# The Pool engine's wait-carrying scratch operation between superblocks of embedding gathers, in the pipelined DLRM/CIN tower kernel

A Trainium2 kernel in raw Bass, reviewed for correctness before it was run.

## The reference

~~~python
import numpy as np
import jax
import jax.numpy as jnp
def _softmax(x, axis=-1):
    return jax.nn.softmax(x, axis=axis)
def _gelu(x):
    return jax.nn.gelu(x, approximate=True)
def _silu(x):
    return jax.nn.silu(x)
def _sigmoid(x):
    return jax.nn.sigmoid(x)
def _layernorm(x, axis=-1, eps=1e-05):
    m = jnp.mean(x, axis=axis, keepdims=True)
    v = jnp.var(x, axis=axis, keepdims=True)
    return (x - m) / jnp.sqrt(v + eps)
def _scatter_add(tgt, idx, src, axis=0):
    return tgt.at[idx].add(src)
def _segment_sum(src, seg, n):
    return jax.ops.segment_sum(src, seg, n)
kernel_name = 'mk_dlrm_tower_d1_rec_r8_c3a659'
def setup_inputs(seed: int=0):
    np.random.seed(seed)
    _w = jnp.asarray
    def _rec_inputs():
        import jax
        import jax.numpy as jnp
        _tk = jax.random.key(seed)
        dense_ctx = jax.random.normal(jax.random.fold_in(_tk, 190), (2048, 16), jnp.float32)
        ids = jnp.stack([jax.random.randint(jax.random.fold_in(_tk, 200 + f), (2048,), 0, v, jnp.int32) for f, v in enumerate([1000, 1250, 12500, 12500, 125000, 125000, 1000, 1000, 1000, 125000, 125000, 1250, 1000, 12500, 1250, 1250, 12500, 1000, 1250, 125000, 1250, 1000, 125000, 1000, 125000, 1000, 1250, 1000, 1250, 1250, 1000, 12500, 125000, 1250, 125000, 1250, 1250, 1000, 1250])], axis=1)
        tbl_0 = 0.05 * jax.random.normal(jax.random.fold_in(_tk, 500 + 0), (1000, 16), jnp.float32)
        tbl_1 = 0.05 * jax.random.normal(jax.random.fold_in(_tk, 500 + 1), (1250, 16), jnp.float32)
        tbl_2 = 0.05 * jax.random.normal(jax.random.fold_in(_tk, 500 + 2), (12500, 16), jnp.float32)
        tbl_3 = 0.05 * jax.random.normal(jax.random.fold_in(_tk, 500 + 3), (12500, 16), jnp.float32)
        tbl_4 = 0.05 * jax.random.normal(jax.random.fold_in(_tk, 500 + 4), (125000, 16), jnp.float32)
        tbl_5 = 0.05 * jax.random.normal(jax.random.fold_in(_tk, 500 + 5), (125000, 16), jnp.float32)
        tbl_6 = 0.05 * jax.random.normal(jax.random.fold_in(_tk, 500 + 6), (1000, 16), jnp.float32)
        tbl_7 = 0.05 * jax.random.normal(jax.random.fold_in(_tk, 500 + 7), (1000, 16), jnp.float32)
        tbl_8 = 0.05 * jax.random.normal(jax.random.fold_in(_tk, 500 + 8), (1000, 16), jnp.float32)
        tbl_9 = 0.05 * jax.random.normal(jax.random.fold_in(_tk, 500 + 9), (125000, 16), jnp.float32)
        tbl_10 = 0.05 * jax.random.normal(jax.random.fold_in(_tk, 500 + 10), (125000, 16), jnp.float32)
        tbl_11 = 0.05 * jax.random.normal(jax.random.fold_in(_tk, 500 + 11), (1250, 16), jnp.float32)
        tbl_12 = 0.05 * jax.random.normal(jax.random.fold_in(_tk, 500 + 12), (1000, 16), jnp.float32)
        tbl_13 = 0.05 * jax.random.normal(jax.random.fold_in(_tk, 500 + 13), (12500, 16), jnp.float32)
        tbl_14 = 0.05 * jax.random.normal(jax.random.fold_in(_tk, 500 + 14), (1250, 16), jnp.float32)
        tbl_15 = 0.05 * jax.random.normal(jax.random.fold_in(_tk, 500 + 15), (1250, 16), jnp.float32)
        tbl_16 = 0.05 * jax.random.normal(jax.random.fold_in(_tk, 500 + 16), (12500, 16), jnp.float32)
        tbl_17 = 0.05 * jax.random.normal(jax.random.fold_in(_tk, 500 + 17), (1000, 16), jnp.float32)
        tbl_18 = 0.05 * jax.random.normal(jax.random.fold_in(_tk, 500 + 18), (1250, 16), jnp.float32)
        tbl_19 = 0.05 * jax.random.normal(jax.random.fold_in(_tk, 500 + 19), (125000, 16), jnp.float32)
        tbl_20 = 0.05 * jax.random.normal(jax.random.fold_in(_tk, 500 + 20), (1250, 16), jnp.float32)
        tbl_21 = 0.05 * jax.random.normal(jax.random.fold_in(_tk, 500 + 21), (1000, 16), jnp.float32)
        tbl_22 = 0.05 * jax.random.normal(jax.random.fold_in(_tk, 500 + 22), (125000, 16), jnp.float32)
        tbl_23 = 0.05 * jax.random.normal(jax.random.fold_in(_tk, 500 + 23), (1000, 16), jnp.float32)
        tbl_24 = 0.05 * jax.random.normal(jax.random.fold_in(_tk, 500 + 24), (125000, 16), jnp.float32)
        tbl_25 = 0.05 * jax.random.normal(jax.random.fold_in(_tk, 500 + 25), (1000, 16), jnp.float32)
        tbl_26 = 0.05 * jax.random.normal(jax.random.fold_in(_tk, 500 + 26), (1250, 16), jnp.float32)
        tbl_27 = 0.05 * jax.random.normal(jax.random.fold_in(_tk, 500 + 27), (1000, 16), jnp.float32)
        tbl_28 = 0.05 * jax.random.normal(jax.random.fold_in(_tk, 500 + 28), (1250, 16), jnp.float32)
        tbl_29 = 0.05 * jax.random.normal(jax.random.fold_in(_tk, 500 + 29), (1250, 16), jnp.float32)
        tbl_30 = 0.05 * jax.random.normal(jax.random.fold_in(_tk, 500 + 30), (1000, 16), jnp.float32)
        tbl_31 = 0.05 * jax.random.normal(jax.random.fold_in(_tk, 500 + 31), (12500, 16), jnp.float32)
        tbl_32 = 0.05 * jax.random.normal(jax.random.fold_in(_tk, 500 + 32), (125000, 16), jnp.float32)
        tbl_33 = 0.05 * jax.random.normal(jax.random.fold_in(_tk, 500 + 33), (1250, 16), jnp.float32)
        tbl_34 = 0.05 * jax.random.normal(jax.random.fold_in(_tk, 500 + 34), (125000, 16), jnp.float32)
        tbl_35 = 0.05 * jax.random.normal(jax.random.fold_in(_tk, 500 + 35), (1250, 16), jnp.float32)
        tbl_36 = 0.05 * jax.random.normal(jax.random.fold_in(_tk, 500 + 36), (1250, 16), jnp.float32)
        tbl_37 = 0.05 * jax.random.normal(jax.random.fold_in(_tk, 500 + 37), (1000, 16), jnp.float32)
        tbl_38 = 0.05 * jax.random.normal(jax.random.fold_in(_tk, 500 + 38), (1250, 16), jnp.float32)
        _rk = jax.random.fold_in(_tk, 7)
        W_top1 = 0.0606339 * jax.random.normal(jax.random.fold_in(_tk, 801), (272, 512), jnp.float32)
        W_top2 = 0.0441942 * jax.random.normal(jax.random.fold_in(_tk, 802), (512, 256), jnp.float32)
        W_top3 = 0.0625 * jax.random.normal(jax.random.fold_in(_tk, 803), (256, 1), jnp.float32)
        b_top1 = jnp.zeros((512,), jnp.float32)
        b_top2 = jnp.zeros((256,), jnp.float32)
        return (dense_ctx, ids, tbl_0, tbl_1, tbl_2, tbl_3, tbl_4, tbl_5, tbl_6, tbl_7, tbl_8, tbl_9, tbl_10, tbl_11, tbl_12, tbl_13, tbl_14, tbl_15, tbl_16, tbl_17, tbl_18, tbl_19, tbl_20, tbl_21, tbl_22, tbl_23, tbl_24, tbl_25, tbl_26, tbl_27, tbl_28, tbl_29, tbl_30, tbl_31, tbl_32, tbl_33, tbl_34, tbl_35, tbl_36, tbl_37, tbl_38, W_top1, b_top1, W_top2, b_top2, W_top3)
    dense_ctx, ids, tbl_0, tbl_1, tbl_2, tbl_3, tbl_4, tbl_5, tbl_6, tbl_7, tbl_8, tbl_9, tbl_10, tbl_11, tbl_12, tbl_13, tbl_14, tbl_15, tbl_16, tbl_17, tbl_18, tbl_19, tbl_20, tbl_21, tbl_22, tbl_23, tbl_24, tbl_25, tbl_26, tbl_27, tbl_28, tbl_29, tbl_30, tbl_31, tbl_32, tbl_33, tbl_34, tbl_35, tbl_36, tbl_37, tbl_38, W_top1, b_top1, W_top2, b_top2, W_top3 = _rec_inputs()
    def _L0_rec_setup():
        import jax, jax.numpy as jnp
        import numpy as np
        B, M0, D = (256, 39, 16)
        CIN_SIZE = [128, 128]
        def _cin(inputs, weights):
            X0 = inputs
            Xi = inputs
            res = []
            for W in weights:
                mi = Xi.shape[1]
                z = jnp.einsum('bmd,bnd->bdmn', X0, Xi)
                z = z.reshape(z.shape[0], z.shape[1], M0 * mi)
                Xi = jnp.einsum('bdp,po->bod', z, W)
                res.append(Xi)
            res = jnp.concatenate(res, axis=1)
            return jnp.sum(res, axis=-1)
        key = jax.random.key(seed)
        k1, k2, k3 = jax.random.split(key, 3)
        inputs = jax.random.normal(k1, (B, M0, D), dtype=jnp.float32)
        W0 = jax.random.normal(k2, (M0 * M0, CIN_SIZE[0]), dtype=jnp.float32) * 0.05
        W1 = jax.random.normal(k3, (M0 * CIN_SIZE[0], CIN_SIZE[1]), dtype=jnp.float32) * 0.05
        return {'inputs': inputs, 'W0': W0, 'W1': W1}
    _L0_rec_all = _L0_rec_setup()
    _L0_rec_in = {k: v for k, v in _L0_rec_all.items() if k in ('W0', 'W1')}
    del _L0_rec_all
    return {'dense_ctx': dense_ctx, 'ids': ids, 'tbl_0': tbl_0, 'tbl_1': tbl_1, 'tbl_2': tbl_2, 'tbl_3': tbl_3, 'tbl_4': tbl_4, 'tbl_5': tbl_5, 'tbl_6': tbl_6, 'tbl_7': tbl_7, 'tbl_8': tbl_8, 'tbl_9': tbl_9, 'tbl_10': tbl_10, 'tbl_11': tbl_11, 'tbl_12': tbl_12, 'tbl_13': tbl_13, 'tbl_14': tbl_14, 'tbl_15': tbl_15, 'tbl_16': tbl_16, 'tbl_17': tbl_17, 'tbl_18': tbl_18, 'tbl_19': tbl_19, 'tbl_20': tbl_20, 'tbl_21': tbl_21, 'tbl_22': tbl_22, 'tbl_23': tbl_23, 'tbl_24': tbl_24, 'tbl_25': tbl_25, 'tbl_26': tbl_26, 'tbl_27': tbl_27, 'tbl_28': tbl_28, 'tbl_29': tbl_29, 'tbl_30': tbl_30, 'tbl_31': tbl_31, 'tbl_32': tbl_32, 'tbl_33': tbl_33, 'tbl_34': tbl_34, 'tbl_35': tbl_35, 'tbl_36': tbl_36, 'tbl_37': tbl_37, 'tbl_38': tbl_38, 'W_top1': W_top1, 'b_top1': b_top1, 'W_top2': W_top2, 'b_top2': b_top2, 'W_top3': W_top3, 'L0_rec_W0': _L0_rec_in['W0'], 'L0_rec_W1': _L0_rec_in['W1']}
def reference(dense_ctx, ids, tbl_0, tbl_1, tbl_2, tbl_3, tbl_4, tbl_5, tbl_6, tbl_7, tbl_8, tbl_9, tbl_10, tbl_11, tbl_12, tbl_13, tbl_14, tbl_15, tbl_16, tbl_17, tbl_18, tbl_19, tbl_20, tbl_21, tbl_22, tbl_23, tbl_24, tbl_25, tbl_26, tbl_27, tbl_28, tbl_29, tbl_30, tbl_31, tbl_32, tbl_33, tbl_34, tbl_35, tbl_36, tbl_37, tbl_38, W_top1, b_top1, W_top2, b_top2, W_top3, L0_rec_W0, L0_rec_W1):
    import jax
    import jax.numpy as jnp
    def _L0_rec_ref(inputs, W0, W1):
        import jax, jax.numpy as jnp
        import numpy as np
        B, M0, D = (256, 39, 16)
        CIN_SIZE = [128, 128]
        def _cin(inputs, weights):
            X0 = inputs
            Xi = inputs
            res = []
            for W in weights:
                mi = Xi.shape[1]
                z = jnp.einsum('bmd,bnd->bdmn', X0, Xi)
                z = z.reshape(z.shape[0], z.shape[1], M0 * mi)
                Xi = jnp.einsum('bdp,po->bod', z, W)
                res.append(Xi)
            res = jnp.concatenate(res, axis=1)
            return jnp.sum(res, axis=-1)
        return _cin(inputs, [W0, W1])
    e = jnp.stack([tbl_0[ids[:, 0]], tbl_1[ids[:, 1]], tbl_2[ids[:, 2]], tbl_3[ids[:, 3]], tbl_4[ids[:, 4]], tbl_5[ids[:, 5]], tbl_6[ids[:, 6]], tbl_7[ids[:, 7]], tbl_8[ids[:, 8]], tbl_9[ids[:, 9]], tbl_10[ids[:, 10]], tbl_11[ids[:, 11]], tbl_12[ids[:, 12]], tbl_13[ids[:, 13]], tbl_14[ids[:, 14]], tbl_15[ids[:, 15]], tbl_16[ids[:, 16]], tbl_17[ids[:, 17]], tbl_18[ids[:, 18]], tbl_19[ids[:, 19]], tbl_20[ids[:, 20]], tbl_21[ids[:, 21]], tbl_22[ids[:, 22]], tbl_23[ids[:, 23]], tbl_24[ids[:, 24]], tbl_25[ids[:, 25]], tbl_26[ids[:, 26]], tbl_27[ids[:, 27]], tbl_28[ids[:, 28]], tbl_29[ids[:, 29]], tbl_30[ids[:, 30]], tbl_31[ids[:, 31]], tbl_32[ids[:, 32]], tbl_33[ids[:, 33]], tbl_34[ids[:, 34]], tbl_35[ids[:, 35]], tbl_36[ids[:, 36]], tbl_37[ids[:, 37]], tbl_38[ids[:, 38]]], axis=1)
    z = _L0_rec_ref(e, L0_rec_W0, L0_rec_W1)
    z = z.reshape(z.shape[0], -1)
    h = jnp.concatenate([z, dense_ctx], axis=1)
    h = jnp.maximum(h @ W_top1 + b_top1, 0.0)
    h = jnp.maximum(h @ W_top2 + b_top2, 0.0)
    y = h @ W_top3
    return y
_drawn_inputs = setup_inputs
def setup_inputs(seed=0):
    import zlib
    import numpy as np
    out = dict(_drawn_inputs(seed))
    spreads = {'b_top1': (0.0, 0.1), 'b_top2': (0.0, 0.1)}
    factors = {'tbl_0': 4.73,
     'tbl_1': 5.096,
     'tbl_2': 4.778,
     'tbl_3': 4.89,
     'tbl_4': 5.072,
     'tbl_5': 5.033,
     'tbl_6': 4.721,
     'tbl_7': 4.87,
     'tbl_8': 4.947,
     'tbl_9': 4.482,
     'tbl_10': 5.142,
     'tbl_11': 4.948,
     'tbl_12': 4.611,
     'tbl_13': 4.404,
     'tbl_14': 4.701,
     'tbl_15': 4.867,
     'tbl_16': 5.071,
     'tbl_17': 4.909,
     'tbl_18': 5.043,
     'tbl_19': 5.257,
     'tbl_20': 4.966,
     'tbl_21': 4.949,
     'tbl_22': 4.85,
     'tbl_23': 4.776,
     'tbl_24': 4.554,
     'tbl_25': 4.54,
     'tbl_26': 5.05,
     'tbl_27': 5.105,
     'tbl_28': 4.838,
     'tbl_29': 4.625,
     'tbl_30': 5.026,
     'tbl_31': 4.465,
     'tbl_32': 4.956,
     'tbl_33': 4.819,
     'tbl_34': 4.756,
     'tbl_35': 4.885,
     'tbl_36': 4.896,
     'tbl_37': 4.903,
     'tbl_38': 5.258,
     'L0_rec_W1': 5.119}
    for name, (base, spread) in spreads.items():
        noise = np.random.default_rng([zlib.crc32(name.encode()), seed]).standard_normal(out[name].shape)
        drawn = base * np.exp(spread * noise) if base else spread * noise
        out[name] = jnp.asarray(drawn.astype(out[name].dtype))
    for name, factor in factors.items():
        out[name] = (out[name] * factor).astype(out[name].dtype)
    return out
~~~

## The kernel before

This version failed with a data race:

~~~text
RaceCondition: Single-core race (core 0)
READ(waited) without proper synchronization with prior op WRITE(waited) which is Pool instruction #87, but this READ is only synchronized with Pool instructions through #7.
Prior Instruction I-635 :  PL TensorTensor wait:S[idx_ready]>=2 out=[dt.float32@waited_set:[[1, 1], [1, 1]]] in=[dt.float32@waited_set:[[1, 1], [1, 1]], dt.float32@waited_set:[[1, 1], [1, 1]]] op=AluOpType.add 
Current Instruction I-891 :  PL TensorTensor wait:S[rest_done]>=R[Pool_tmp_888] out=[dt.float32@waited_set:[[1, 1], [1, 1]]] in=[dt.float32@waited_set:[[1, 1], [1, 1]], dt.float32@waited_set:[[1, 1], [1, 1]]] op=AluOpType.add 
~~~

~~~python
import numpy as np
import concourse.bass as bass
from concourse import mybir
from contextlib import ExitStack
F32, BF16, I32 = mybir.dt.float32, mybir.dt.bfloat16, mybir.dt.int32
ACT, ALU = mybir.ActivationFunctionType, mybir.AluOpType
BATCH, FIELDS, DIM = 2048, 39, 16
OUT = 128
DENSE, HID1, HID2 = 16, 512, 256
P = 128
TILE = 128
SUPER = 256
CHUNK = 32
COLS = CHUNK * DIM
N_SUPER = BATCH // SUPER
CHUNKS = SUPER // CHUNK
TILE_CHUNKS = TILE // CHUNK
PARTS = 3
ROWS = PARTS * FIELDS
ROTATIONS = ((0, 1, 6, 31, 0), (0, 2, 12, 23, 13), (0, 3, 7, 22))
SLOTS = 5
SLOT_DMAS = [16 * sum(u < len(r) for r in ROTATIONS) for u in range(SLOTS)]
SLOT_PAIRS = ((0, 1), (0, 2), (1, 2), (0, 3), (1, 3), (2, 3), (0, 4))
GROUPS = len(SLOT_PAIRS)
LAST_ROWS = 2 * FIELDS
SUBS = COLS // P
SUB_SAMPLES = P // DIM
MOMENTS = FIELDS + 1
TURN = DIM // 2
Z_BUFS = 4
GATHERED = FIELDS * 16
def split_chunk(k, start):
    return k % TILE_CHUNKS == (2 if start and k < TILE_CHUNKS else 1)
def shared_uses(k, start, last):
    at = k % TILE_CHUNKS
    if start and k < TILE_CHUNKS:
        uses = {2: [(0, "base"), (2, "diag")], 3: [(0, "turn0"), (2, "turn1"), (4, "base"), (5, "diag")]}.get(at)
    else:
        uses = {2: [(0, "base"), (2, "diag"), (4, "turn0"), (6, "turn1")], 3: [(1, "base"), (3, "diag")]}.get(at)
    uses = uses or [(0, "base"), (2, "diag")]
    if last and k == CHUNKS - 1:
        uses = [u for u in uses if u[1] != "base"]
    if last and k >= TILE_CHUNKS:
        uses = [u for u in uses if "turn" not in u[1]]
    return uses
def group_rows(g):
    return ROWS if g < GROUPS - 1 else LAST_ROWS
def tower(nc, dense_t, ids, tables, pair_w, w1, w_top1a, w_top1b, b_top1, w_top2, b_top2, w_top3,
          select_const, ident_const, mask_const, out):
    ctx = ExitStack()
    with ctx:
        def sb(name, shape, dt=F32):
            return ctx.enter_context(nc.sbuf_tensor(name, shape, dt))
        def sem(name):
            return ctx.enter_context(nc.semaphore(name))
        pair_raw = sb("pair_raw", [ROWS, GROUPS, 2, OUT])
        w0_sb = sb("w0_sb", [ROWS, GROUPS, OUT])
        w1_sb = sb("w1_sb", [OUT, FIELDS, OUT])
        top1a_sb = sb("top1a_sb", [P, 2, HID1])
        top1b_sb = sb("top1b_sb", [DENSE, HID1])
        top2_sb = sb("top2_sb", [P, HID1 // P, HID2])
        top3_sb = sb("top3_sb", [P, HID2 // P])
        bias1_sb = sb("bias1_sb", [P, HID1 // P])
        bias2_sb = sb("bias2_sb", [P, HID2 // P])
        dense_sb = sb("dense_sb", [DENSE, BATCH])
        select_raw = sb("select_raw", [ROWS, ROWS])
        select_sb = sb("select_sb", [ROWS, ROWS], BF16)
        ident_raw = sb("ident_raw", [P, P])
        ident_sb = sb("ident_sb", [P, P], BF16)
        mask_sb = sb("mask_sb", [P, SUB_SAMPLES])
        ids_sb = sb("ids_sb", [P, 2 * N_SUPER + 2, FIELDS], I32)
        idx_sb = sb("idx_sb", [P, 2, 2, FIELDS], I32)
        emb = sb("emb", [P, 2, 2, FIELDS * DIM])
        rest = sb("rest", [P, FIELDS * DIM])
        parts = sb("parts", [P, PARTS, FIELDS * DIM], BF16)
        cols = sb("cols", [ROWS, 2, TILE * DIM], BF16)
        slots = sb("slots", [ROWS, 2, SLOTS, COLS])
        pairs = sb("pairs", [ROWS, Z_BUFS, COLS])
        x1_sb = sb("x1_sb", [P, 2, SUBS * OUT])
        diag = sb("diag", [P, 2, SUBS, SUB_SAMPLES, MOMENTS])
        moments = sb("moments", [OUT, MOMENTS, SUPER])
        res_sb = sb("res_sb", [P, 2, SUPER])
        hid1_sb = sb("hid1_sb", [P, HID1 // P, SUPER])
        hid2_sb = sb("hid2_sb", [P, HID2 // P, SUPER])
        y_sb = sb("y_sb", [1, SUPER])
        waited = sb("waited", [1, 1])
        x1_ps = [ctx.enter_context(nc.psum_tensor(f"x1_ps{i}", [P, SUBS * OUT], F32)) for i in range(2)]
        mom_ps = [ctx.enter_context(nc.psum_tensor(f"mom_ps{i}", [P, 512], F32)) for i in range(2)]
        misc_ps = ctx.enter_context(nc.psum_tensor("misc_ps", [P, 512], F32))
        top_ps = ctx.enter_context(nc.psum_tensor("top_ps", [P, 2, SUPER], F32))
        turn_ps = misc_ps[:, :].bitcast(BF16).rearrange("p (d b) -> p d b", b=TILE)
        MOM = SUB_SAMPLES * MOMENTS
        ids_loaded, idx_ready = sem("ids_loaded"), sem("idx_ready")
        gathered = [sem(f"gathered{t}") for t in range(2)]
        sel_loaded, pair_loaded, w1_loaded, top_loaded = (
            sem("sel_loaded"), sem("pair_loaded"), sem("w1_loaded"), sem("top_loaded"))
        waited_ready = sem("waited_ready")
        const_ready, ones_ready, w0_ready = sem("const_ready"), sem("ones_ready"), sem("w0_ready")
        high_done, rest_done, middle_done, split_done = (
            sem("high_done"), sem("rest_done"), sem("middle_done"), sem("split_done"))
        turned, cols_done = sem("turned"), sem("cols_done")
        base_sel, base_done = sem("base_sel"), sem("base_done")
        slot_loaded = [[sem(f"slot_loaded{b}_{u}") for u in range(SLOTS)] for b in range(2)]
        pairs_done, pairs_used = sem("pairs_done"), sem("pairs_used")
        x1_done = sem("x1_done")
        diag_sel, diag_done = sem("diag_sel"), sem("diag_done")
        mom_sum, mom_done = sem("mom_sum"), sem("mom_done")
        cin2_sum, res_done = sem("cin2_sum"), sem("res_done")
        hid1_sum, hid1_done = sem("hid1_sum"), sem("hid1_done")
        hid2_sum, hid2_done = sem("hid2_sum"), sem("hid2_done")
        y_sum, y_done, y_stored = sem("y_sum"), sem("y_done"), sem("y_stored")
        def at_least(eng, semaphore, value):
            if not isinstance(value, int) or value > 0:
                eng.wait_ge(semaphore, value)
        def over_superblocks(eng, one):
            one(0)
            with eng.Fori(1, N_SUPER - 1) as sb_i:
                one(sb_i)
            one(N_SUPER - 1)
        def is_last(s):
            return isinstance(s, int) and s == N_SUPER - 1
        block = ctx.enter_context(nc.Block())
        @block.sync
        def _(sp):
            def rotate(c, k):
                sp.wait_ge(base_done, c + 1)
                b = k % 2
                for u in range(1, SLOTS):
                    for j in range(PARTS):
                        if u < len(ROTATIONS[j]):
                            r = ROTATIONS[j][u]
                            sp.dma_start(slots[j * FIELDS:(j + 1) * FIELDS, b, u, :],
                                         slots[r:r + FIELDS, b, 0, :]).then_inc(slot_loaded[b][u], 16)
            sp.dma_start(ids_sb[:, :, :], ids).then_inc(ids_loaded, 16)
            sp.dma_start(select_raw[:, :], select_const).then_inc(sel_loaded, 16)
            sp.dma_start(ident_raw[:, :], ident_const).then_inc(sel_loaded, 16)
            sp.dma_start(mask_sb[:, :], mask_const).then_inc(sel_loaded, 16)
            sp.dma_start(pair_raw[:, :, :, :], pair_w).then_inc(pair_loaded, 16)
            sp.dma_start(w1_sb[:, :, :], w1).then_inc(w1_loaded, 16)
            for dst, src in ((top1a_sb, w_top1a), (top1b_sb, w_top1b), (top2_sb, w_top2),
                             (top3_sb, w_top3), (bias1_sb, b_top1), (bias2_sb, b_top2),
                             (dense_sb, dense_t)):
                sp.dma_start(dst.ap(), src).then_inc(top_loaded, 16)
            def store_y(s):
                at_least(sp, y_done, s + 1)
                sp.dma_start(out[bass.ds(s * SUPER, SUPER), :].rearrange("b o -> o b"),
                             y_sb[:, :]).then_inc(y_stored, 16)
            rotate(0, 0)
            def superblock(s):
                start = isinstance(s, int) and s == 0
                for k in range(CHUNKS):
                    if not (is_last(s) and k == CHUNKS - 1):
                        rotate(CHUNKS * s + k + 1, (k + 1) % CHUNKS)
                    if k == 5 and not start:
                        store_y(s - 1)
            over_superblocks(sp, superblock)
            store_y(N_SUPER - 1)
            sp.wait_ge(y_stored, 16 * N_SUPER)
        @block.gpsimd
        def _(pool):
            nc.gpsimd.memset(diag[:, 0], 0.0).then_inc(ones_ready, 1)
            nc.gpsimd.memset(diag[:, 1], 0.0).then_inc(ones_ready, 1)
            def superblock(s, b):
                for t in range(2):
                    for f in range(FIELDS):
                        pool.indirect_dma_start(
                            out=emb[:, b, t, f * DIM:(f + 1) * DIM], out_offset=None, in_=tables[f],
                            in_offset=bass.IndirectOffsetOnAxis(ap=idx_sb[:, b, t, f:f + 1], axis=0),
                        ).then_inc(gathered[t], 16)
            def before_next(s):
                for t in range(2):
                    pool.wait_ge(gathered[t], GATHERED * (s + 1))
                pool.wait_ge(idx_ready, s + 2)
                at_least(pool, rest_done, 2 * s)
                nc.gpsimd.tensor_tensor(waited[:, :], waited[:, :], waited[:, :], ALU.add)
            nc.gpsimd.memset(waited[:, :], 0.0).then_inc(waited_ready, 1)
            pool.wait_ge(waited_ready, 1)
            pool.wait_ge(idx_ready, 1)
            superblock(0, 0)
            before_next(0)
            with pool.Fori(0, N_SUPER // 2 - 1) as pair:
                superblock(2 * pair + 1, 1)
                before_next(2 * pair + 1)
                superblock(2 * pair + 2, 0)
                before_next(2 * pair + 2)
            superblock(N_SUPER - 1, 1)
        @block.scalar
        def _(act):
            act.wait_ge(sel_loaded, 48)
            nc.scalar.copy(select_sb[:, :], select_raw[:, :]).then_inc(const_ready, 1)
            nc.scalar.copy(ident_sb[:, :], ident_raw[:, :]).then_inc(const_ready, 1)
            def high_part(s, t):
                act.wait_ge(gathered[t], GATHERED * (s + 1))
                at_least(act, turned, 2 * (2 * s + t))
                nc.scalar.copy(parts[:, 0, :], emb[:, s % 2, t, :]).then_inc(high_done, 1)
            def middle_part(s, t):
                act.wait_ge(rest_done, 2 * s + t + 1)
                nc.scalar.copy(parts[:, 1, :], rest[:, :]).then_inc(middle_done, 1)
            def store_cols(s, t, half):
                act.wait_ge(turned, 2 * (2 * s + t) + half + 1)
                dst = cols[:, t, :].rearrange("p (b d) -> p b d", d=DIM)[:, :, half * TURN:(half + 1) * TURN]
                nc.scalar.copy(dst, turn_ps[:ROWS].rearrange("p d b -> p b d")).then_inc(cols_done, 1)
            def store_base(c, k):
                act.wait_ge(base_sel, c + 1)
                at_least(act, pairs_done, GROUPS * (c - 1))
                nc.scalar.copy(slots[:, k % 2, 0, :], misc_ps[:ROWS, :]).then_inc(base_done, 1)
            def store_x1(c, k):
                act.wait_ge(pairs_used, GROUPS * (c + 1))
                at_least(act, mom_sum, SUBS * (c - 1))
                nc.scalar.copy(x1_sb[:, k % 2, :], x1_ps[k % 2][:, :]).then_inc(x1_done, 1)
            def store_moments(c, k, j):
                act.wait_ge(mom_sum, SUBS * c + j + 1)
                first = (k * SUBS + j) * SUB_SAMPLES
                nc.scalar.copy(moments[:, :, first:first + SUB_SAMPLES],
                               mom_ps[j % 2][:, :MOM].rearrange("p (b m) -> p m b", m=MOMENTS)).then_inc(mom_done, 1)
            def store_results(s):
                act.wait_ge(cin2_sum, s + 1)
                act.wait_ge(mom_done, SUBS * CHUNKS * (s + 1))
                nc.scalar.copy(res_sb[:, 0, :], moments[:, FIELDS, :]).then_inc(res_done, 1)
                nc.scalar.copy(res_sb[:, 1, :], top_ps[:, 0, :]).then_inc(res_done, 1)
            def hidden1(s, half):
                act.wait_ge(hid1_sum, 2 * s + half + 1)
                for j in range(2):
                    o = 2 * half + j
                    nc.scalar.activation(hid1_sb[:, o, :], top_ps[:, j, :], ACT.Relu,
                                         bias=bias1_sb[:, o:o + 1]).then_inc(hid1_done, 1)
            def hidden2(s):
                act.wait_ge(hid2_sum, s + 1)
                for j in range(HID2 // P):
                    nc.scalar.activation(hid2_sb[:, j, :], top_ps[:, j, :], ACT.Relu,
                                         bias=bias2_sb[:, j:j + 1]).then_inc(hid2_done, 1)
            def store_result(s):
                act.wait_ge(y_sum, s + 1)
                at_least(act, y_stored, 16 * s)
                nc.scalar.copy(y_sb[:, :], top_ps[0:1, 0, :]).then_inc(y_done, 1)
            TOP_STEPS = [store_results, lambda s: hidden1(s, 0), lambda s: hidden1(s, 1), hidden2, store_result]
            def superblock(s):
                first = isinstance(s, int) and s == 0
                for k in range(CHUNKS):
                    c = CHUNKS * s + k
                    before = not (first and k == 0)
                    split = split_chunk(k, first) and not (is_last(s) and k >= TILE_CHUNKS)
                    t = (k // TILE_CHUNKS + 1) % 2
                    s_t = s if t else s + 1
                    uses = dict(shared_uses(k, first, is_last(s)))
                    k1 = (k - 1) % CHUNKS
                    if before:
                        store_x1(c - 1, k1)
                    for g in range(GROUPS):
                        use = uses.get(g)
                        if use == "base":
                            store_base(c + 1, k + 1)
                        elif use in ("turn0", "turn1"):
                            store_cols(s_t, t, int(use[-1]))
                        if 1 <= g <= SUBS and before:
                            store_moments(c - 1, k1, g - 1)
                        if split and g == 4:
                            high_part(s_t, t)
                        if split and g == 6:
                            middle_part(s_t, t)
                    if not first and k < len(TOP_STEPS):
                        TOP_STEPS[k](s - 1)
            high_part(0, 0)
            middle_part(0, 0)
            store_cols(0, 0, 0)
            store_cols(0, 0, 1)
            store_base(0, 0)
            act.wait_ge(top_loaded, 7 * 16)
            over_superblocks(act, superblock)
            c = N_SUPER * CHUNKS - 1
            store_x1(c, CHUNKS - 1)
            for j in range(SUBS):
                store_moments(c, CHUNKS - 1, j)
            for step in TOP_STEPS:
                step(N_SUPER - 1)
        @block.vector
        def _(dve):
            def rest_part(s, t):
                dve.wait_ge(high_done, 2 * s + t + 1)
                nc.vector.tensor_tensor(rest[:, :], emb[:, s % 2, t, :], parts[:, 0, :], ALU.subtract).then_inc(rest_done, 1)
            def low_part(s, t):
                dve.wait_ge(middle_done, 2 * s + t + 1)
                nc.vector.tensor_tensor(parts[:, 2, :], rest[:, :], parts[:, 1, :], ALU.subtract).then_inc(split_done, 1)
            def multiply(s, k, g):
                c = CHUNKS * s + k
                n, nk = GROUPS * c + g, GROUPS * k + g
                a, b = SLOT_PAIRS[g]
                if g == 0:
                    dve.wait_ge(base_done, c + 1)
                if a == 0:
                    dve.wait_ge(slot_loaded[k % 2][b], SLOT_DMAS[b] * (CHUNKS // 2 * s + k // 2 + 1))
                at_least(dve, pairs_used, n + 1 - Z_BUFS)
                r = group_rows(g)
                nc.vector.tensor_tensor(pairs[:r, nk % Z_BUFS, :], slots[:r, k % 2, a, :], slots[:r, k % 2, b, :],
                                        ALU.mult).then_inc(pairs_done, 1)
            def fill_diagonal(c, k):
                dve.wait_ge(diag_sel, c + 1)
                at_least(dve, mom_sum, SUBS * (c - 1))
                fields = misc_ps[:, :SUBS * FIELDS].rearrange("p (j m) -> p j m", m=FIELDS)
                shape = [P, SUBS, SUB_SAMPLES, FIELDS]
                nc.vector.tensor_tensor(
                    diag[:, k % 2, :, :, 0:FIELDS], fields.unsqueeze(2).to_broadcast(shape),
                    mask_sb[:, :].unsqueeze(1).unsqueeze(3).to_broadcast(shape), ALU.mult,
                ).then_inc(diag_done, 1)
            def take_indices(s, b):
                nc.vector.tensor_copy(idx_sb[:, b], ids_sb[:, bass.ds(2 * s, 2), :]).then_inc(idx_ready, 1)
            dve.wait_ge(ids_loaded, 16)
            take_indices(0, 0)
            take_indices(1, 1)
            dve.wait_ge(ones_ready, 2)
            dve.wait_ge(sel_loaded, 48)
            for b in range(2):
                nc.vector.tensor_copy(diag[:, b, :, :, FIELDS],
                                      mask_sb[:, :].unsqueeze(1).to_broadcast([P, SUBS, SUB_SAMPLES])).then_inc(ones_ready, 1)
            dve.wait_ge(pair_loaded, 16)
            nc.vector.tensor_tensor(w0_sb[:, :, :], pair_raw[:, :, 0, :], pair_raw[:, :, 1, :], ALU.add).then_inc(w0_ready, 1)
            rest_part(0, 0)
            low_part(0, 0)
            def superblock(s):
                first = isinstance(s, int) and s == 0
                for k in range(CHUNKS):
                    split = split_chunk(k, first) and not (is_last(s) and k >= TILE_CHUNKS)
                    t = (k // TILE_CHUNKS + 1) % 2
                    s_t = s if t else s + 1
                    for g in range(GROUPS):
                        multiply(s, k, g)
                    fill_diagonal(CHUNKS * s + k, k)
                    if split:
                        rest_part(s_t, t)
                        low_part(s_t, t)
                    if k == 3 and not is_last(s):
                        for tile in range(2):
                            dve.wait_ge(gathered[tile], GATHERED * (s + 1))
                        take_indices(s + 2, s % 2)
            over_superblocks(dve, superblock)
        @block.tensor
        def _(pe):
            mm = nc.tensor.matmul
            def turn(s, t, half):
                pe.wait_ge(split_done, 2 * s + t + 1)
                by_dim = parts[:, :, :].rearrange("p a (m d) -> p d (a m)", d=DIM)
                for i in range(TURN):
                    last = nc.tensor.transpose(turn_ps[:ROWS, i, :], by_dim[:, half * TURN + i, :], ident_sb[:, :])
                last.then_inc(turned, 1)
            def column_range(k):
                first = k % TILE_CHUNKS * COLS
                return cols[:, k // TILE_CHUNKS % 2, first:first + COLS]
            def select_base(c, k):
                mm(misc_ps[:ROWS, :], select_sb[:, :], column_range(k),
                   start=True, stop=True).then_inc(base_sel, 1)
            def select_diagonal(k):
                for j in range(SUBS):
                    last = mm(misc_ps[:, j * FIELDS:(j + 1) * FIELDS], column_range(k)[:, j * P:(j + 1) * P],
                              select_sb[:, 0:FIELDS], start=True, stop=True)
                last.then_inc(diag_sel, 1)
            def cin1(c, k, g):
                r = group_rows(g)
                if g == 0:
                    at_least(pe, x1_done, c - 1)
                for j in range(SUBS):
                    last = mm(x1_ps[k % 2][:, j * OUT:(j + 1) * OUT],
                              pairs[:r, (GROUPS * k + g) % Z_BUFS, j * P:(j + 1) * P], w0_sb[:r, g, :],
                              start=(g == 0 and j == 0), stop=(g == GROUPS - 1), skip_group_check=True)
                last.then_inc(pairs_used, 1)
            def sum_moments(c, k, j):
                if j == 0:
                    pe.wait_ge(x1_done, c + 1)
                    pe.wait_ge(diag_done, c + 1)
                at_least(pe, mom_done, SUBS * c + j - 1)
                mm(mom_ps[j % 2][:, :MOM], x1_sb[:, k % 2, j * OUT:(j + 1) * OUT], diag[:, k % 2, j, :, :],
                   start=True, stop=True).then_inc(mom_sum, 1)
            def cin2(s):
                pe.wait_ge(mom_done, SUBS * CHUNKS * (s + 1))
                at_least(pe, y_done, s)
                for m in range(FIELDS):
                    last = mm(top_ps[:, 0, :], w1_sb[:, m, :], moments[:, m, :], start=(m == 0), stop=(m == FIELDS - 1))
                last.then_inc(cin2_sum, 1)
            def hidden1(s, half):
                if half:
                    pe.wait_ge(hid1_done, 4 * s + 2)
                else:
                    pe.wait_ge(res_done, 2 * (s + 1))
                for j in range(2):
                    o = (2 * half + j) * P
                    for i in range(2):
                        mm(top_ps[:, j, :], top1a_sb[:, i, o:o + P], res_sb[:, i, :], start=(i == 0), stop=False)
                    last = mm(top_ps[:, j, :], top1b_sb[:, o:o + P], dense_sb[:, bass.ds(s * SUPER, SUPER)],
                              start=False, stop=True)
                last.then_inc(hid1_sum, 1)
            def hidden2(s):
                pe.wait_ge(hid1_done, 4 * (s + 1))
                for j in range(HID2 // P):
                    for i in range(HID1 // P):
                        last = mm(top_ps[:, j, :], top2_sb[:, i, j * P:(j + 1) * P], hid1_sb[:, i, :],
                                  start=(i == 0), stop=(i == HID1 // P - 1))
                last.then_inc(hid2_sum, 1)
            def result(s):
                pe.wait_ge(hid2_done, 2 * (s + 1))
                for i in range(HID2 // P):
                    last = mm(top_ps[0:1, 0, :], top3_sb[:, i:i + 1], hid2_sb[:, i, :],
                              start=(i == 0), stop=(i == HID2 // P - 1))
                last.then_inc(y_sum, 1)
            TOP_STEPS = [cin2, lambda s: hidden1(s, 0), lambda s: hidden1(s, 1), hidden2, result]
            pe.wait_ge(const_ready, 2)
            turn(0, 0, 0)
            pe.wait_ge(cols_done, 1)
            turn(0, 0, 1)
            pe.wait_ge(cols_done, 2)
            select_base(0, 0)
            pe.wait_ge(w0_ready, 1)
            pe.wait_ge(ones_ready, 4)
            pe.wait_ge(w1_loaded, 16)
            pe.wait_ge(top_loaded, 7 * 16)
            def shared_use(s, k, use):
                first, last = isinstance(s, int) and s == 0, is_last(s)
                uses = [u for _, u in shared_uses(k, first, last)]
                c, t = CHUNKS * s + k, (k // TILE_CHUNKS + 1) % 2
                s_t = s if t else s + 1
                if use != uses[0]:
                    prior, kp = uses[uses.index(use) - 1], k
                elif first and k == 0:
                    prior, kp = "base", -1
                else:
                    prior, kp = shared_uses((k - 1) % CHUNKS, first, False)[-1][1], k - 1
                if prior == "base":
                    pe.wait_ge(base_done, c - k + kp + 2)
                elif prior == "diag":
                    pe.wait_ge(diag_done, c - k + kp + 1)
                else:
                    tiles = 2 * s + k // TILE_CHUNKS + (1 if kp // TILE_CHUNKS == k // TILE_CHUNKS else 0)
                    pe.wait_ge(cols_done, 2 * tiles + int(prior[-1]) + 1)
                if use == "base":
                    if (k + 1) % TILE_CHUNKS == 0:
                        pe.wait_ge(cols_done, 2 * (2 * s + (k + 1) // TILE_CHUNKS + 1))
                    select_base(c + 1, (k + 1) % CHUNKS)
                elif use == "diag":
                    select_diagonal(k)
                else:
                    turn(s_t, t, int(use[-1]))
            def superblock(s):
                first = isinstance(s, int) and s == 0
                for k in range(CHUNKS):
                    c = CHUNKS * s + k
                    before = not (first and k == 0)
                    uses = dict(shared_uses(k, first, is_last(s)))
                    for g in range(GROUPS):
                        if g in uses:
                            shared_use(s, k, uses[g])
                        pe.wait_ge(pairs_done, GROUPS * c + g + 1)
                        cin1(c, k, g)
                        if 1 <= g <= SUBS and before:
                            sum_moments(c - 1, (k - 1) % CHUNKS, g - 1)
                    if not first and k < len(TOP_STEPS):
                        TOP_STEPS[k](s - 1)
            over_superblocks(pe, superblock)
            c = N_SUPER * CHUNKS - 1
            for j in range(SUBS):
                sum_moments(c, CHUNKS - 1, j)
            for step in TOP_STEPS:
                step(N_SUPER - 1)
def select_constant():
    rows = np.arange(ROWS) % FIELDS
    return (rows[:, None] == rows[None, :]).astype(np.float32)
def pair_rows():
    j, m = np.divmod(np.arange(ROWS), FIELDS)
    turn = np.array([[r[u] if u < len(r) else -1 for u in range(SLOTS)] for r in ROTATIONS])
    a, b = np.array(SLOT_PAIRS).T
    x, y = ((m[:, None] + turn[j][:, i]) % FIELDS for i in (a, b))
    return x * FIELDS + y, y * FIELDS + x, x == y, (turn[j][:, a] < 0) | (turn[j][:, b] < 0)
def kernel(**inputs):
    import concourse.bacc as bacc
    from concourse.bass_utils import run_bass_kernel_spmd
    a = {k: np.ascontiguousarray(v) for k, v in inputs.items()}
    w0, rows = a["L0_rec_W0"], pair_rows()
    pair_w = np.stack([w0[rows[0]], w0[rows[1]]], axis=2)
    pair_w[rows[2], 1] = 0
    pair_w[rows[3]] = 0
    arrays = {
        "dense_t": a["dense_ctx"].T,
        "ids": np.pad(a["ids"], ((0, SUPER), (0, 0))).reshape(-1, TILE, FIELDS).transpose(1, 0, 2),
        **{f"tbl_{f}": a[f"tbl_{f}"] for f in range(FIELDS)},
        "pair_w": pair_w,
        "w1": a["L0_rec_W1"].reshape(FIELDS, OUT, OUT).transpose(1, 0, 2),
        "w_top1a": a["W_top1"][:2 * P].reshape(2, P, HID1).transpose(1, 0, 2),
        "w_top1b": a["W_top1"][2 * P:],
        "b_top1": a["b_top1"].reshape(HID1 // P, P).T,
        "w_top2": a["W_top2"].reshape(HID1 // P, P, HID2).transpose(1, 0, 2),
        "b_top2": a["b_top2"].reshape(HID2 // P, P).T,
        "w_top3": a["W_top3"][:, 0].reshape(HID2 // P, P).T,
        "select_const": select_constant(),
        "ident_const": np.eye(P, dtype=np.float32),
        "mask_const": (np.arange(P)[:, None] // DIM == np.arange(SUB_SAMPLES)).astype(np.float32),
    }
    arrays = {f"in_{k}": np.ascontiguousarray(v) for k, v in arrays.items()}
    nc = bacc.Bacc("TRN2", target_bir_lowering=False, num_devices=1)
    ap = {k[3:]: nc.dram_tensor(k, v.shape, mybir.dt.from_np(v.dtype), kind="ExternalInput").ap()
          for k, v in arrays.items()}
    out = nc.dram_tensor("out_y", (BATCH, 1), F32, kind="ExternalOutput").ap()
    tower(nc, ap["dense_t"], ap["ids"], [ap[f"tbl_{f}"] for f in range(FIELDS)], ap["pair_w"], ap["w1"],
          ap["w_top1a"], ap["w_top1b"], ap["b_top1"], ap["w_top2"], ap["b_top2"], ap["w_top3"],
          ap["select_const"], ap["ident_const"], ap["mask_const"], out)
    r = run_bass_kernel_spmd(nc, [arrays], core_ids=[0])
    return r.results[0]["out_y"]
~~~

## The change

Between superblocks, the Pool engine must wait until the earlier gathers have landed, the next indices are in place and the embedding buffer is free. A one-element `tensor_tensor` carries those waits. The scratch tensor now has two columns: column 0 is a constant zero written once by the memset, and column 1 receives the result. No trip of the Pool loop reads what an earlier trip wrote, which removes the reported read-after-write race on `waited`.

~~~diff
--- before.py
+++ after.py
@@ -82,9 +82,9 @@
         res_sb = sb("res_sb", [P, 2, SUPER])
         hid1_sb = sb("hid1_sb", [P, HID1 // P, SUPER])
         hid2_sb = sb("hid2_sb", [P, HID2 // P, SUPER])
         y_sb = sb("y_sb", [1, SUPER])
-        waited = sb("waited", [1, 1])
+        waited = sb("waited", [1, 2])
         x1_ps = [ctx.enter_context(nc.psum_tensor(f"x1_ps{i}", [P, SUBS * OUT], F32)) for i in range(2)]
         mom_ps = [ctx.enter_context(nc.psum_tensor(f"mom_ps{i}", [P, 512], F32)) for i in range(2)]
         misc_ps = ctx.enter_context(nc.psum_tensor("misc_ps", [P, 512], F32))
         top_ps = ctx.enter_context(nc.psum_tensor("top_ps", [P, 2, SUPER], F32))
@@ -171,9 +171,9 @@
                 for t in range(2):
                     pool.wait_ge(gathered[t], GATHERED * (s + 1))
                 pool.wait_ge(idx_ready, s + 2)
                 at_least(pool, rest_done, 2 * s)
-                nc.gpsimd.tensor_tensor(waited[:, :], waited[:, :], waited[:, :], ALU.add)
+                nc.gpsimd.tensor_tensor(waited[:, 1:2], waited[:, 0:1], waited[:, 0:1], ALU.add)
             nc.gpsimd.memset(waited[:, :], 0.0).then_inc(waited_ready, 1)
             pool.wait_ge(waited_ready, 1)
             pool.wait_ge(idx_ready, 1)
             superblock(0, 0)
~~~

## The check

The check is the build for the chip, then a run in the instruction-level simulator with its race detector on. The run must end, and the outputs must be finite and agree with the reference within bounds. The ways it can end:

A. it passes
B. a data race: two accesses to the same memory (SBUF, PSUM or DRAM) that nothing orders, a PSUM bank conflict among them
C. a semaphore race: a wait that different increments can meet, or an increment or clear that is not ordered with a wait and can change what the wait sees
D. deadlock or hang: instructions wait on each other for ever, whether the build finds the cycle, the simulator stops, or the run times out
E. NaN or inf turns up in an output or on the way
F. wrong values: finite, but they differ from the reference by more than the check allows
G. a read of memory that was never written or still holds another tile's data, or an access out of bounds
H. the build refuses the kernel: no space, an operand or instruction that the hardware rules do not allow, or a check of the builder such as low-precision accumulation
I. the chip stops the program with an error

## The review, before the run

**The changed lines.** `waited[:, 0:1]` is written only by `nc.gpsimd.memset(waited[:, :], 0.0)`. `pool.wait_ge(waited_ready, 1)` orders that memset before every later read, so the reported read-after-write is gone.

Column 1 is still written by each of the seven `before_next` calls, with no semaphore between them. That is write-after-write on one engine, at the same partition. The Trainium skill's GPSIMD reference gives each core fixed partitions and warns about reads of what a different core wrote, so the same core makes these writes in order. The PE already writes `x1_ps` repeatedly in `cin1` without waits. Whether the detector exempts this Pool case is not certain, and it is the main route to B.

**Gather buffers.**
- `emb`: `before_next(s)` waits `rest_done >= 2*s`, so tiles of superblock s-1 have been read by DVE, and by ACT through `high_done`. Safe.
- `idx_sb`: Pool waits `idx_ready >= s+2`, and DVE waits both `gathered` semaphores at `GATHERED*(s+1)` before rewriting. Safe.
- `ids_sb` has 18 tiles, and the last `take_indices` reads 16 and 17, which are padding. In bounds.
- The Pool loop covers s = 1..6, and superblock 7 follows. Counts match.

**Other buffers.**
- `slots`: `store_base` waits `pairs_done >= GROUPS*(c-1)`. Those multiplies waited on all four rotated slots. Safe.
- `pairs`, `x1_sb`, `diag`, `x1_ps` and `mom_ps`: each reuse distance agrees with its wait.
- `moments`: `store_results` waits `cin2_sum` at k=0, before k=1 overwrites. ACT's own read of `moments[:, FIELDS, :]` before that overwrite is ordered through `x1_done`, which `sum_moments` waits for, and `mom_sum`.
- `top_ps`, `res_sb`, `hid1_sb`, `hid2_sb` and `y_sb`: chained through the top-layer semaphores. Safe.
- `parts` and `rest`: chained through high, rest, middle, split and turned. Safe.

**The shared PSUM bank `misc_ps`.** `shared_use` works out which use came before and waits for its consumer. The steady-state superblocks check out. At k=0 the prior use is the diag of k=7, with `diag_done >= c`. At k=7 the prior is `turn1` of k=6, with tile 2s+2.

The last superblock does not agree. For the first use in a chunk the code takes `shared_uses((k - 1) % CHUNKS, first, False)[-1][1]`, with `last` fixed to False.

At s=7, k=7, `shared_uses(7, False, True)` drops "base", leaving `[(3, "diag")]`, so diag is the first use. The lookup of k=6 with `last=False` gives base, diag, turn0, turn1, so `prior = "turn1"` and `kp = 6`. The actual superblock filtered those turns out with `if last and k >= TILE_CHUNKS`.

The wait becomes:
- `tiles = 2*7 + 1 + 1 = 16`
- `pe.wait_ge(cols_done, 2*16 + 1 + 1)`, which is 34

`cols_done` is incremented only in `store_cols`, twice per tile:
- before the loop, tile (0,0): 2
- superblock 0, k=3 and k=6: 4
- superblocks 1 to 6, k=2 and k=6: 24
- superblock 7, k=2 only: 2

The total is 32, for 16 tiles. ACT uses the same filtered list at s=7, k=6, so it makes no further increment. PE therefore stops at k=7, g=3 and never issues `select_diagonal(7)`.

DVE then waits for ever in `fill_diagonal` on `diag_sel`, while ACT and SP wait on results that never come. The earlier run stopped near superblock 1, far before this place, so that failure says nothing about it.

**Shapes, build and numerics.** No instruction kind changes, and the one-element slices are valid fp32 operands. The preceding version already built. The three-way bf16 split and the fp32 matmuls raise no separate concern, and no final value is reached anyway.

**Least trusted place:** the prior-use lookup in `shared_use` at s=7, k=7. The unsynchronised column-1 writes come second, because a report on them would come earlier in the run.

Chances: A 2%, B 24%, C 2%, D 67%, E 1%, F 2%, G 1%, H 1%, I 0%.

Forecast: D

## The result

The version failed with a data race.

~~~text
RaceCondition: Single-core race (core 0)
WRITE(waited) without proper synchronization with prior op WRITE(waited) which is Pool instruction #87, but this WRITE is only synchronized with Pool instructions through #7.
Prior Instruction I-635 :  PL TensorTensor wait:S[idx_ready]>=2 out=[dt.float32@waited_set+1:[[2, 1], [1, 1]]] in=[dt.float32@waited_set:[[2, 1], [1, 1]], dt.float32@waited_set:[[2, 1], [1, 1]]] op=AluOpType.add 
Current Instruction I-891 :  PL TensorTensor wait:S[rest_done]>=R[Pool_tmp_888] out=[dt.float32@waited_set+1:[[2, 1], [1, 1]]] in=[dt.float32@waited_set:[[2, 1], [1, 1]], dt.float32@waited_set:[[2, 1], [1, 1]]] op=AluOpType.add 
~~~

## The repair

A later version passed the same check. Against the failing version:

~~~diff
--- before.py
+++ after.py
@@ -172,7 +172,8 @@
                     pool.wait_ge(gathered[t], GATHERED * (s + 1))
                 pool.wait_ge(idx_ready, s + 2)
                 at_least(pool, rest_done, 2 * s)
-                nc.gpsimd.tensor_tensor(waited[:, 1:2], waited[:, 0:1], waited[:, 0:1], ALU.add)
+                pool.wait_ge(waited_ready, s + 1)
+                nc.gpsimd.tensor_tensor(waited[:, 1:2], waited[:, 0:1], waited[:, 0:1], ALU.add).then_inc(waited_ready, 1)
             nc.gpsimd.memset(waited[:, :], 0.0).then_inc(waited_ready, 1)
             pool.wait_ge(waited_ready, 1)
             pool.wait_ge(idx_ready, 1)
@@ -421,7 +422,7 @@
                 elif first and k == 0:
                     prior, kp = "base", -1
                 else:
-                    prior, kp = shared_uses((k - 1) % CHUNKS, first, False)[-1][1], k - 1
+                    prior, kp = shared_uses((k - 1) % CHUNKS, first, last and k > 0)[-1][1], k - 1
                 if prior == "base":
                     pe.wait_ge(base_done, c - k + kp + 2)
                 elif prior == "diag":
~~~

## Which parts matter

Each of these was run through the same check:

- only the part of the repair at lines 175 to 175 (from `nc.gpsimd.tensor_tensor(waited[:, 1:2], waited[:, 0:1], waited[:, 0:1]`) of the failing version: deadlocked ("DeadlockException: Deadlock detected! / simulate(): machine quiescent with 42 timeline(s) still parked — deadlock: /   core 0 I-1974: parked on SemWait { wait: SyncWait { sync_type: semaphore, id: 135, ant_name: Some("mom_sum"), wait_mode: sem_ge_imm, wait_value: Some(251), wait_reg: None }, receive_overhead_ns: 8 }")
- only the part of the repair at lines 424 to 424 (from `prior, kp = shared_uses((k - 1) % CHUNKS, first, False)[-1][1], k - 1`) of the failing version: failed with a data race, as before

## Why

**The fault.** Two Pool instructions emitted from one line of `before_next` (I-635 before the loop, I-891 inside it) write the same bytes, and no semaphore orders them:

`nc.gpsimd.tensor_tensor(waited[:, 1:2], waited[:, 0:1], waited[:, 0:1], ALU.add)`

The instruction has no `.then_inc`, and nothing between these two instructions waits for it to complete. The change moved the result to column 1 and left the inputs in column 0. That removed the read after write: the first report said READ of `waited`, the second says WRITE at `waited_set+1`. The write after write stayed, because every call of `before_next` still writes the same element.

**How the message arises.** The prior instruction I-635 carries `S[idx_ready]>=2`, a literal. The code emits `pool.wait_ge(idx_ready, s + 2)`, so this is `before_next(0)`. There `at_least(pool, rest_done, 2 * s)` has value 0 and emits nothing, which leaves the `idx_ready` wait as the last one.

The current instruction I-891 waits on `rest_done` against a register, so it belongs to a call inside the `Fori`. The first such call to run is s = 1. The message does not name the trip.

That call's waits are on `gathered`, `idx_ready` and `rest_done`. None of them depends on completion of the earlier `tensor_tensor`. The checker therefore counts it as ordered only after Pool instruction #7, while the prior write is #87. Pool program order is not accepted as ordering here.

**What removes it.** The repair appends `.then_inc(waited_ready, 1)` to the operation and puts `pool.wait_ge(waited_ready, s + 1)` before it. The memset brings `waited_ready` to 1, so s = 0 passes. After `before_next(0)` to `before_next(s - 1)` the count is s + 1. At s = 6 the wait is for 7: the memset plus six operations. Each write now waits for the completion of the one before. That is real ordering, although no instruction reads column 1.

**The other line.** The edit at line 424 has nothing to do with this race: with that part alone, the run failed with a data race as before. It cures a second fault that lies later in the run.

With only the Pool part the kernel deadlocked, and the parked wait shown is `mom_sum` for 251. `store_moments` waits for `SUBS * c + j + 1`, and 4·62 + 2 + 1 = 251. That is ACT at s = 7, k = 7, g = 3.

In code order, PE's g = 3 trip there runs `shared_use(7, 7, "diag")` first and `sum_moments(62, 6, 2)`, which would supply 251, after it. The unrepaired lookup makes `shared_use` wait for `cols_done` of 34, while ACT makes only 32 increments. PE's own parked wait is not printed, but the arithmetic and the value 251 agree.

With `last and k > 0` the prior use becomes the diag of k = 6, and the wait becomes `diag_done` of 63. The version with both parts passed.

**Not settled.** No run shows whether the scratch operation is needed at all. Giving each call its own column would also separate the writes (not run).

## On a chip

Most likely only the checker objects to this race. In the code every trip writes 0 + 0 to column 1 and nothing reads it; the Trainium skill's "GPSIMD Engine Reference" warns of reading partitions that a different core wrote, whereas these writes all go to one partition and so to one core. No chip run is shown.

## The review in hindsight

The review named the cause, gave it 24%, and even noted that a report on it "would come earlier in the run", yet chose D. The step that went wrong is the weight given to "the same core makes these writes in order. The PE already writes `x1_ps` repeatedly in `cin1` without waits."

Both statements may hold, but the review let a chip argument about one Q7 core, and an analogy with PE, count for what the detector accepts on Pool, which it had itself called "not certain". The earlier report already pointed the other way, though for a read after a write. There the write and the flagged read were the same single element on the same partition, hence the same core, and the detector still said "only synchronized with Pool instructions through #7". Program order on Pool did not count, and the changed operation still had no `.then_inc`.

The deadlock trace was correct. The run with only the Pool part of the repair stopped on `mom_sum` at 251, exactly the wait that a PE stopped at k=7, g=3 leaves unmet. It was the second failure, and the check stops at the first.

## What to carry to other kernels

When a change removes a reported race by splitting a buffer, list every remaining pair on the new locations: separating reads from writes leaves write against write wherever the instruction runs more than once on the same bytes. Read the earlier report for what the detector counts as order; here Pool program order was not enough even for one element on one partition. When two faults are found, work out which one the run reaches first before choosing between them.
